# A change to a kernel

A Trainium2 kernel in Tile for eight cores. Each change is traced through the code before it is run; then its result is given, and at the end why.

## The inputs

From the reference program:

~~~python
kernel_name = 'mk_audio_tower_d1_tok_audfeat768_r4_da238d'
~~~

The reference program's inputs, by name, type and shape, before any split over the cores:

~~~text
x: bfloat16 [64, 256, 192]
L0_tok_W_w: bfloat16 [192, 192]
L0_tok_W_b: bfloat16 [192]
L0_tok_b: bfloat16 [192]
L0_tok_V_w: bfloat16 [1, 192]
L0_tok_V_b: bfloat16 [1]
L0_tok_P_w: bfloat16 [192, 192]
L0_tok_P_b: bfloat16 [192]
L0_attn_basis_w: bfloat16 [64, 192]
L0_attn_core: bfloat16 [64, 64]
L0_attn_head_residual: bfloat16 [12, 64, 64]
L0_attn_value_w: bfloat16 [192, 192]
L0_attn_value_b: bfloat16 [192]
L0_ffn_gate_weight: bfloat16 [8, 192]
L0_ffn_gate_bias: bfloat16 [8]
L0_ffn_w1: bfloat16 [8, 128, 192]
L0_ffn_w2: bfloat16 [8, 192, 128]
L0_ffn_w3: bfloat16 [8, 128, 192]
L0_ffn_sw1: bfloat16 [128, 192]
L0_ffn_sw2: bfloat16 [192, 128]
L0_ffn_sw3: bfloat16 [128, 192]
~~~

## The kernel

This version passes the check below.

~~~python
import concourse.bass as bass
import concourse.tile as tile
from concourse import mybir
from concourse.libnrt import (
    PhysicalAddress,
    get_dma_mask_from_physical,
    logical_to_physical_core_id,
)
F32 = mybir.dt.float32
BF = mybir.dt.bfloat16
FH = mybir.dt.float16
AF = mybir.ActivationFunctionType
OP = mybir.AluOpType
AX = mybir.AxisListType
NB = 8
P = 127
D = 192
NH = 12
E = 9
EPS = 1e-5
def input_shard_spec():
    every = ("core_a", "core_b", "hbm")
    return {
        "x": (every, None, None),
        "L0_ffn_w1": (every, None, None),
        "L0_ffn_w3": (every, None, None),
        "L0_ffn_w2": (every, None, None),
    }
def _gather_route(arm):
    me = arm.logical % 8
    dst = logical_to_physical_core_id(arm.logical - me, arm.node_id_4, trn_type="TRN2")
    src = logical_to_physical_core_id(arm.logical, arm.node_id_4, trn_type="TRN2")
    pa = PhysicalAddress.from_phys(dst)
    return me, pa.rid, pa.pnc, get_dma_mask_from_physical(src, dst)
def kernel(tc, ins, outs):
    nc = tc.nc
    out = outs[0][:]
    ins = {k: v[:] for k, v in ins.items()}
    with (
        tc.tile_pool(name="const", bufs=1) as cp,
        tc.tile_pool(name="work", bufs=2) as wp,
        tc.tile_pool(name="small", bufs=3) as sp,
        tc.tile_pool(name="ps", bufs=1, space=bass.MemoryType.PSUM) as ps,
    ):
        _body(tc, nc, ins, out, cp, wp, sp, ps)
def _body(tc, nc, ins, out, cp, wp, sp, ps):
    V, S, G, T, SY = nc.vector, nc.scalar, nc.gpsimd, nc.tensor, nc.sync
    nbufs = {"s": 4, "c": 2, "m": 2}
    def small(tag, dtype=F32):
        return ps.tile([128, 512] if dtype == F32 else [128, 1024], dtype, name=tag, tag=tag, bufs=nbufs[tag])
    x = ins["x"]
    xt = cp.tile([128, NB, 2, D], BF, name="xt")
    xs = cp.tile([128, NB, 2, D], BF, name="xs")
    W1 = cp.tile([128, 192], BF, name="W1")
    W1x = cp.tile([128, 192], BF, name="W1x")
    W2z = cp.tile([128, 192], BF, name="W2z")
    W2y = cp.tile([128, 192], BF, name="W2y")
    BDn = cp.tile([128, 128], BF, name="BDn")
    Ww = ins["L0_tok_W_w"]
    ident = cp.tile([128, 128], BF, name="ident")
    G.memset(ident[:], 0.0)
    G.affine_select(out=ident[:], in_=ident[:], compare_op=OP.not_equal, fill=1.0, base=0,
                    pattern=[[-1, 128]], channel_multiplier=1)
    idh = cp.tile([128, 128], FH, name="idh")
    G.tensor_copy(out=idh[:], in_=ident[:])
    V.memset(W2z[64:128, :], 0.0)
    V.memset(W2y[0:64, :], 0.0)
    S.dma_start(out=W1[:], in_=Ww[0:128, :])
    S.dma_start(out=W2z[0:64, :], in_=Ww[128:192, :])
    for b0, n in ((0, 2), (2, 2), (4, 4)):
        if b0 == 4:
            SY.dma_start(out=W2y[64:128, :], in_=Ww[128:192, :])
        SY.dma_start(out=xt[:, b0:b0 + n], in_=x[b0:b0 + n].rearrange("b (j l) f -> j b l f", l=2))
    vec = cp.tile([128, 2, 3], BF, name="vec")
    srcs = (ins["L0_tok_W_b"], ins["L0_tok_b"], ins["L0_tok_V_w"][0])
    for k in range(3):
        S.dma_start(out=vec[:, 0, k:k + 1], in_=srcs[k][0:128].unsqueeze(1))
    for k in range(3):
        for l in range(2):
            G.dma_start(out=vec[64 * l:64 * l + 64, 1, k:k + 1], in_=srcs[k][128:192].unsqueeze(1))
    vb_bc = cp.tile([128, 1], BF, name="vbb")
    G.dma_start(out=vb_bc[:], in_=ins["L0_tok_V_b"].partition_broadcast(128))
    bas = cp.tile([64, D], BF, name="bas")
    SY.dma_start(out=bas[:], in_=ins["L0_attn_basis_w"][:, :])
    val = cp.tile([96, 2, D], BF, name="val")
    SY.dma_start(out=val[:], in_=ins["L0_attn_value_w"].rearrange("(c p) f -> p c f", p=96))
    Paug = cp.tile([96, 2, 193], BF, name="Paug")
    SY.dma_start(out=Paug[:, :, 0:192], in_=ins["L0_tok_P_w"].rearrange("(c p) f -> p c f", p=96))
    SY.dma_start(out=Paug[:, :, 192:193], in_=ins["L0_tok_P_b"].rearrange("(c p one) -> p c one", p=96, one=1))
    core = cp.tile([64, 64], BF, name="core")
    SY.dma_start(out=core[:], in_=ins["L0_attn_core"][:, :])
    hr = cp.tile([64, NH, 64], BF, name="hr")
    SY.dma_start(out=hr[:], in_=ins["L0_attn_head_residual"].rearrange("h r s -> r h s"))
    for h in range(2):
        b0 = 4 * h
        SY.dma_start(out=xs[0:P, b0:b0 + 4],
                     in_=x[b0:b0 + 4, 2:256, :].rearrange("b (j l) f -> j b l f", l=2))
    vbias = cp.tile([128, D], BF, name="vbias")
    SY.dma_start(out=vbias[:], in_=ins["L0_attn_value_b"].partition_broadcast(128))
    gw = cp.tile([8, D], BF, name="gw")
    SY.dma_start(out=gw[:], in_=ins["L0_ffn_gate_weight"][:, :])
    gbias = cp.tile([128, 8], BF, name="gbias")
    SY.dma_start(out=gbias[:], in_=ins["L0_ffn_gate_bias"].partition_broadcast(128))
    w13 = cp.tile([128, 2, 2, D], BF, name="w13")
    w2n = cp.tile([96, 2, 2, 128], BF, name="w2n")
    for k, (n1, n3, n2) in enumerate((("L0_ffn_w1", "L0_ffn_w3", "L0_ffn_w2"), ("L0_ffn_sw1", "L0_ffn_sw3", "L0_ffn_sw2"))):
        a1, a3, a2 = ((ins[n][0] if k == 0 else ins[n]) for n in (n1, n3, n2))
        SY.dma_start(out=w13[:, k, 0, :], in_=a1)
        SY.dma_start(out=w13[:, k, 1, :], in_=a3)
        SY.dma_start(out=w2n[:, k], in_=a2.rearrange("(c p) i -> p c i", p=96))
    WT = cp.tile([128, 6, 128], BF, name="WT")
    WA, WB, BD = WT[:, 0:3], WT[:, 3:5], WT[:, 5]
    biasT = cp.tile([128, 2], F32, name="biasT")
    Vc = cp.tile([128, 3], BF, name="Vc")
    warm = cp.tile([128, 512], BF, name="warm")
    def fill(n):
        wps = small("m")
        for _ in range(n):
            T.matmul(wps[:], lhsT=warm[:, 0:128], rhs=warm[:], start=True, stop=True, skip_group_check=True)
    def prep_tok():
        V.memset(warm[:], 0.0)
        fill(8)
        V.memset(W1x[:], 0.0)
        V.memset(BDn[:], 0.0)
        V.memset(Vc[:], 0.0)
        V.tensor_copy(out=W1x[:, 64:128], in_=W1[:, 128:192])
    def prep_w():
        pw = small("m", BF)
        V.tensor_copy(out=BDn[0:64, 0:64], in_=W2z[0:64, 128:192])
        V.tensor_copy(out=BDn[64:128, 64:128], in_=W2y[64:128, 128:192])
        fill(1)
        for k, m in enumerate((W1[:, 0:128], W2z[:, 0:128], W2y[:, 0:128], W1x[:, 64:192], W1x[:, 0:128], BDn[:])):
            T.transpose(pw[:, 128 * k:128 * k + 128], m, ident[:])
        V.tensor_copy(out=WT[:].rearrange("p a n -> p (a n)"), in_=pw[:, 0:768])
    def prep_vec():
        V.tensor_tensor(out=biasT[:], in0=vec[:, :, 0], in1=vec[:, :, 1], op=OP.add)
    def prep_vc():
        V.tensor_copy(out=Vc[:, 0:1], in_=vec[:, 0, 2:3])
        for l in range(2):
            V.tensor_copy(out=Vc[64 * l:64 * l + 64, 1 + l:2 + l], in_=vec[64 * l:64 * l + 64, 1, 2:3])
    xTa = cp.tile([128, 2, 2, 512], BF, name="xTa")
    xTb = cp.tile([128, 2, 512], BF, name="xTb")
    A1 = cp.tile([128, 2, 2, 512], BF, name="A1")
    A2 = cp.tile([128, 2, 512], BF, name="A2")
    w = cp.tile([128, NB, 4], F32, name="w")
    B = cp.tile([128, NB, 4, P], FH, name="B")
    attT = cp.tile([128, 2, NB * P], FH, name="attT")
    G.memset(attT[96:97, 1, :], 1.0)
    xc = [wp.tile([128, 4, 2, 64], BF, name="xc", tag="xc") for _ in range(2)]
    def tok_x(h):
        for q in (0, 2):
            i = V.tensor_copy(out=xc[h][:, q:q + 2], in_=xt[:, 4 * h + q:4 * h + q + 2, :, 128:192])
        return i
    def tok_a(h):
        ta, tb = small("s", BF), small("s", BF)
        for q in range(4):
            T.transpose(tb[:, q * 128:q * 128 + 128], xt[:, 4 * h + q, 1, 0:128], ident[:])
        S.copy(out=xTb[:, h, :], in_=tb[:, 0:512])
        for q in range(4):
            T.transpose(ta[:, q * 128:q * 128 + 128], xt[:, 4 * h + q, 0, 0:128], ident[:])
            T.transpose(ta[:, 512 + q * 128:640 + q * 128], xc[h][:, q].rearrange("p l f -> p (l f)"), ident[:])
        return V.tensor_copy(out=xTa[:, h].rearrange("p l n -> p (l n)"), in_=ta[:])
    def tok_b(h):
        for l in range(2):
            a = small("s")
            T.matmul(a[:], lhsT=WA[:, 0, :], rhs=(xTb[:, h, :] if l else xTa[:, h, 0, :]), start=True, stop=False)
            T.matmul(a[:], lhsT=WB[:, l, :], rhs=xTa[:, h, 1, :], start=False, stop=True)
            S.activation(out=A1[:, h, l, :], in_=a[:], func=AF.Tanh, bias=biasT[:, 0:1])
        a2 = small("s")
        T.matmul(a2[:], lhsT=WA[:, 1, :], rhs=xTa[:, h, 0, :], start=True, stop=False)
        T.matmul(a2[:], lhsT=WA[:, 2, :], rhs=xTb[:, h, :], start=False, stop=False)
        T.matmul(a2[:], lhsT=BD[:], rhs=xTa[:, h, 1, :], start=False, stop=True)
        S.activation(out=A2[:, h], in_=a2[:], func=AF.Tanh, bias=biasT[:, 1:2])
    def tok_c(h):
        sc = small("c")
        for q in range(4):
            for s in range(2):
                c0 = q * 4 + 2 * s
                n0 = q * 128 + s
                T.matmul(sc[0:P, c0:c0 + 2], lhsT=A2[:, h, n0:n0 + P], rhs=Vc[:, 1:3], start=True, stop=False, skip_group_check=True)
                for l in range(2):
                    mm = T.matmul(sc[0:P, c0 + l:c0 + l + 1], lhsT=A1[:, h, l, n0:n0 + P], rhs=Vc[:, 0:1], start=False, stop=True, skip_group_check=True)
        return mm, sc
    def tok_s(h, sc):
        s4 = sp.tile([128, 4, 4], F32, name="s4")
        V.tensor_scalar(out=s4[0:P].rearrange("p a b -> p (a b)"), in0=sc[0:P, 0:16], scalar1=vb_bc[0:P], scalar2=None, op0=OP.add)
        mx = sp.tile([128, 4], F32, name="mx4")
        V.tensor_reduce(out=mx[0:P], in_=s4[0:P], axis=AX.X, op=OP.max)
        V.tensor_tensor(out=s4[0:P], in0=s4[0:P], in1=mx[0:P].unsqueeze(2).to_broadcast([P, 4, 4]), op=OP.subtract)
        e4 = sp.tile([128, 4, 4], F32, name="e4")
        S.activation(out=e4[0:P], in_=s4[0:P], func=AF.Exp)
        z4 = sp.tile([128, 4], F32, name="z4")
        V.tensor_reduce(out=z4[0:P], in_=e4[0:P], axis=AX.X, op=OP.add)
        r4 = sp.tile([128, 4], F32, name="r4")
        V.reciprocal(out=r4[0:P], in_=z4[0:P])
        V.tensor_tensor(out=w[0:P, 4 * h:4 * h + 4, :], in0=e4[0:P], in1=r4[0:P].unsqueeze(2).to_broadcast([P, 4, 4]), op=OP.mult)
        for q in range(4):
            b = 4 * h + q
            if q >= 2 and h == 0:
                V.tensor_tensor(out=B[0:P, b], in0=idh[0:P, 0:P].unsqueeze(1).to_broadcast([P, 4, P]),
                                in1=w[0:P, b, :].unsqueeze(2).to_broadcast([P, 4, P]), op=OP.mult)
                continue
            G.affine_select(out=B[0:P, b], in_=w[0:P, b, :].unsqueeze(2).to_broadcast([P, 4, P]),
                            compare_op=OP.is_equal, fill=0.0, base=0, pattern=[[0, 4], [-1, P]], channel_multiplier=1)
    def tok_d(h):
        at = [small("s"), small("s")]
        for q in range(4):
            b = 4 * h + q
            for c in range(2):
                for k in range(4):
                    src = (xt if k < 2 else xs)[0:P, b, k % 2, 96 * c:96 * c + 96]
                    mm = T.matmul(at[c][0:96, q * P:q * P + P], lhsT=src, rhs=B[0:P, b, k, :], start=(k == 0), stop=(k == 3))
        return at
    def tok_e(h, at):
        V.tensor_copy(out=attT[0:96, 0, h * 508:h * 508 + 508], in_=at[0][0:96, 0:508])
        S.copy(out=attT[0:96, 1, h * 508:h * 508 + 508], in_=at[1][0:96, 0:508])
    R = cp.tile([96, 2, 512], FH, name="R")
    Wall = cp.tile([128, 2, 512], FH, name="Wall")
    Mh = cp.tile([128, NH, 64], BF, name="Mh")
    basc = cp.tile([64, D], FH, name="basc")
    valc = cp.tile([96, 2, D], FH, name="valc")
    G.memset(R[:, :, 0:192], 0.0)
    for c in range(2):
        G.tensor_copy(out=R[:, c, 96 * c:96 * c + 96], in_=ident[0:96, 0:96])
    def prep_proj():
        bm = sp.tile([64, 1], F32, name="bm")
        V.tensor_reduce(out=bm[:], in_=bas[:], axis=AX.X, op=OP.add)
        V.tensor_scalar(out=bm[:], in0=bm[:], scalar1=1.0 / D, scalar2=None, op0=OP.mult)
        V.tensor_scalar(out=basc[:], in0=bas[:], scalar1=bm[:], scalar2=None, op0=OP.subtract)
        vm = sp.tile([96, 2], F32, name="vm")
        V.tensor_reduce(out=vm[:], in_=val[:], axis=AX.X, op=OP.add)
        V.tensor_scalar(out=vm[:], in0=vm[:], scalar1=1.0 / D, scalar2=None, op0=OP.mult)
        for c in range(2):
            V.tensor_scalar(out=valc[:, c, :], in0=val[:, c, :], scalar1=vm[:, c:c + 1], scalar2=None, op0=OP.subtract)
    def prep_r():
        rp = small("m", FH)
        for c in range(2):
            o = c * 256
            T.transpose(rp[0:96, o:o + 64], basc[:, 96 * c:96 * c + 96], idh[0:64, 0:64])
            for c2 in range(2):
                T.transpose(rp[0:96, o + 64 + 96 * c2:o + 160 + 96 * c2], valc[:, c2, 96 * c:96 * c + 96], idh[0:96, 0:96])
        rv = rp[0:96, 0:512].rearrange("p (c n) -> p c n", c=2)
        S.copy(out=R[:, :, 192:256], in_=rv[:, :, 0:64])
        S.copy(out=R[:, :, 256:512], in_=rv[:, :, 0:256])
    def prep_wall():
        for c in range(2):
            m = 96 if c == 0 else 97
            wq = small("m")
            for k in range(2):
                T.matmul(wq[0:m, :], lhsT=Paug[:, k, 96 * c:96 * c + m], rhs=R[:, k, :], start=(k == 0), stop=(k == 1))
            S.copy(out=Wall[0:m, c, :], in_=wq[0:m, :])
    hs = cp.tile([64, 64], F32, name="hs")
    def prep_hs():
        V.tensor_reduce(out=hs[:], in_=hr[:].rearrange("p h s -> p s h"), axis=AX.X, op=OP.add)
    def prep_head():
        G.memset(Mh[64:128], 0.0)
        cm = sp.tile([64, 64], F32, name="cm")
        V.tensor_tensor(out=cm[:], in0=core[:], in1=hs[:], op=OP.subtract)
        V.tensor_scalar(out=cm[:], in0=cm[:], scalar1=1.0 / (8 * NH), scalar2=None, op0=OP.mult)
        V.scalar_tensor_tensor(out=Mh[0:64], in0=hr[:], scalar=0.125, in1=cm[:].unsqueeze(1).to_broadcast([64, NH, 64]),
                               op0=OP.mult, op1=OP.add)
    hl = cp.tile([128, NB, 512], F32, name="hl")
    vaug = cp.tile([128, NB, NH, 17], BF, name="vaug")
    G.memset(vaug[:, :, :, 16:17], 1.0)
    latd = cp.tile([128, NB, 128], BF, name="latd")
    latEO = cp.tile([128, 2, NB * P], BF, name="latEO")
    G.memset(latEO[:], 0.0)
    Qs = cp.tile([128, 6, NB * P], BF, name="Qs")
    mhalf = cp.tile([128, 1], F32, name="mhalf")
    G.memset(mhalf[:], -0.5)
    def rstd_of(st, n):
        mv = sp.tile([128, 2], F32, name="mv")
        V.bn_aggr(out=mv[0:P], in_=st[0:P])
        rs = sp.tile([128, 1], F32, name="rs")
        ve = sp.tile([128, 1], F32, name="ve")
        V.tensor_scalar(out=ve[0:P], in0=mv[0:P, 1:2], scalar1=EPS, scalar2=None, op0=OP.add)
        G.tensor_tensor(out=rs[0:P], in0=ve[0:P], in1=mhalf[0:P], op=OP.pow)
        return mv, rs
    def proj_mm(h):
        for q in range(4):
            b = 4 * h + q
            pj = small("s")
            T.matmul(pj[0:P, :], lhsT=attT[0:96, 0, b * P:b * P + P], rhs=Wall[0:96, 0, :], start=True, stop=False)
            T.matmul(pj[0:P, :], lhsT=attT[0:97, 1, b * P:b * P + P], rhs=Wall[0:97, 1, :], start=False, stop=True)
            S.copy(out=hl[0:P, b, :], in_=pj[0:P, :])
    def proj_st(h):
        mv = sp.tile([128, 4, 2], F32, name="mvp")
        for q in range(4):
            b = 4 * h + q
            st = sp.tile([128, 6], F32, name="st")
            V.bn_stats(out=st[0:P], in_=hl[0:P, b, 0:192])
            V.bn_aggr(out=mv[0:P, q, :], in_=st[0:P])
        return mv
    def proj_rs(h, mv):
        ve = sp.tile([128, 4], F32, name="vep")
        rs = sp.tile([128, 4], F32, name="rsp")
        V.tensor_scalar(out=ve[0:P], in0=mv[0:P, :, 1], scalar1=EPS, scalar2=None, op0=OP.add)
        G.tensor_tensor(out=rs[0:P], in0=ve[0:P], in1=mhalf[0:P].to_broadcast([P, 4]), op=OP.pow)
        return rs
    def proj_ld(h, rs):
        for q in range(4):
            b = 4 * h + q
            V.tensor_scalar(out=latd[0:P, b, :], in0=hl[0:P, b, 192:320], scalar1=rs[0:P, q:q + 1], scalar2=None, op0=OP.mult)
    def proj_v(h, rs):
        for q in range(4):
            b = 4 * h + q
            V.scalar_tensor_tensor(out=vaug[0:P, b, :, 0:16], in0=hl[0:P, b, 320:512].rearrange("p (h e) -> p h e", h=NH),
                                   scalar=rs[0:P, q:q + 1], in1=vbias[0:P].rearrange("p (h e) -> p h e", h=NH), op0=OP.mult, op1=OP.add)
    def proj_lat(h):
        lt = small("c" if h == 0 else "m", BF)
        for q in range(4):
            T.transpose(lt[:, q * 128:q * 128 + P], latd[0:P, 4 * h + q, :], ident[0:P, 0:P])
        hh = slice(h * 508, h * 508 + 508)
        lv = lt[:, 0:512].rearrange("p (q n) -> p q n", q=4)[:, :, 0:P]
        V.tensor_copy(out=latEO[0:64, 0, hh].rearrange("p (q n) -> p q n", q=4), in_=lv[0:64])
        V.tensor_copy(out=latEO[64:128, 1, hh].rearrange("p (q n) -> p q n", q=4), in_=lv[64:128])
    def proj_q(h, prs):
        hh = slice(h * 508, h * 508 + 508)
        for pr in prs:
            qp = small("s" if h == 0 else "m")
            T.matmul(qp[:, 0:508], lhsT=Mh[:, 2 * pr:2 * pr + 2, :], rhs=latEO[:, 0, hh], start=True, stop=True)
            if pr % 2:
                S.copy(out=Qs[:, pr, hh], in_=qp[:, 0:508])
            else:
                V.tensor_copy(out=Qs[:, pr, hh], in_=qp[:, 0:508])
    h2 = cp.tile([128, NB, D], F32, name="h2")
    xn2 = cp.tile([128, NB, D], FH, name="xn2")
    exs, cxs = {}, {}
    def score(b, g):
        bs = slice(b * P, b * P + P)
        ex = wp.tile([128, 2, 381], BF, name="ex", bufs=4)
        for par in range(2):
            sT = small("s")
            T.matmul(sT[0:P, 0:381], lhsT=latEO[:, par, bs], rhs=Qs[:, 3 * g:3 * g + 3, bs], start=True, stop=True)
            S.activation(out=ex[0:P, par, :], in_=sT[0:P, 0:381], func=AF.Exp)
        exs[b, g] = ex
    def ctx(b, g):
        if g == 0:
            cxs[b] = small("c")
        cx, ex = cxs[b], exs.pop((b, g))
        for par in range(2):
            for u in range(3):
                hd = 2 * (3 * g + u) + par
                T.matmul(cx[0:P, hd * 17:hd * 17 + 17], lhsT=ex[0:P, par, u * P:u * P + P], rhs=vaug[0:P, b, hd, :],
                         start=True, stop=True, skip_group_check=True)
    def fin(b):
        cx = cxs.pop(b)
        cv = cx[0:P, 0:204].rearrange("p (h e) -> p h e", h=NH)
        rz = sp.tile([128, NH], F32, name="rz")
        V.reciprocal(out=rz[0:P], in_=cv[:, :, 16])
        cn = sp.tile([128, NH, 16], F32, name="cn")
        V.tensor_tensor(out=cn[0:P], in0=cv[:, :, 0:16], in1=rz[0:P].unsqueeze(2).to_broadcast([P, NH, 16]), op=OP.mult)
        G.tensor_tensor(out=h2[0:P, b, :], in0=cn[0:P].rearrange("p h e -> p (h e)"), in1=hl[0:P, b, 0:192], op=OP.add)
        if b % 2 == 0:
            return
        mv = sp.tile([128, 2, 2], F32, name="mv")
        for u in range(2):
            st = sp.tile([128, 6], F32, name="st")
            V.bn_stats(out=st[0:P], in_=h2[0:P, b - 1 + u, :])
            V.bn_aggr(out=mv[0:P, u, :], in_=st[0:P])
        ve = sp.tile([128, 2], F32, name="ve")
        V.tensor_scalar(out=ve[0:P], in0=mv[0:P, :, 1], scalar1=EPS, scalar2=None, op0=OP.add)
        rs = sp.tile([128, 2], F32, name="rs")
        G.tensor_tensor(out=rs[0:P], in0=ve[0:P], in1=mhalf[0:P].to_broadcast([P, 2]), op=OP.pow)
        for u in range(2):
            V.tensor_scalar(out=xn2[0:P, b - 1 + u, :], in0=h2[0:P, b - 1 + u, :], scalar1=mv[0:P, u, 0:1], scalar2=rs[0:P, u:u + 1],
                            op0=OP.subtract, op1=OP.mult)
    WF = 704
    wown = [cp.tile([128, WF], BF, name=f"wown{k}") for k in range(2)]
    wexp = cp.tile([128, 8, WF], BF, name="wexp")
    def w13T(e, wh, c):
        o = (wh * 2 + c) * 128
        return wexp[:, e, o:o + 128] if e < 8 else wown[1][:, o:o + 128]
    def w2T(e):
        return wexp[:, e, 512:704] if e < 8 else wown[1][:, 512:704]
    gT = cp.tile([96, 2, 8], BF, name="gT")
    def prep_gw():
        pg = small("m", BF)
        for c in range(2):
            T.transpose(pg[0:96, 8 * c:8 * c + 8], gw[:, 96 * c:96 * c + 96], ident[0:8, 0:8])
        V.tensor_copy(out=gT[:], in_=pg[0:96, 0:16].rearrange("p (c e) -> p c e", c=2))
    def pad_w():
        for k in range(2):
            G.memset(wown[k][96:128, 0:512], 0.0)
    def prep_w13(k):
        pt = small("m", BF)
        for wh in range(2):
            for c in range(2):
                o = (wh * 2 + c) * 128
                T.transpose(pt[0:96, o:o + 128], w13[:, k, wh, 96 * c:96 * c + 96], ident[:])
        for c in range(2):
            T.transpose(pt[:, 512 + 96 * c:608 + 96 * c], w2n[:, k, c, :], ident[0:96, 0:96])
        S.copy(out=wown[k][0:96, 0:512], in_=pt[0:96, 0:512])
        S.copy(out=wown[k][:, 512:704], in_=pt[:, 512:704])
    selb = cp.tile([128, 8], F32, name="selb")
    tie = cp.tile([128, 8], F32, name="tie")
    def prep_gate():
        for e in range(8):
            G.memset(tie[:, e:e + 1], -2e-7 * e)
        G.tensor_tensor(out=selb[:], in0=gbias[:], in1=tie[:], op=OP.add)
    cwT_d = nc.dram_tensor("cwT_d", [2, 32, P], BF)
    pieces = ((0, 4), (4, 3), (7, 1))
    stages = [nc.dram_tensor(f"stage{k}", [8, n, P, D], BF)[:] for k, (_, n) in enumerate(pieces)]
    osb = cp.tile([128, NB, D], BF, name="osb")
    cwb = cp.tile([128, 2, 4, 8, P], BF, name="cwb")
    def ffn_norm(h, res):
        xp = small("m", FH)
        for c in range(2):
            for q in range(4):
                T.transpose(xp[0:96, c * 512 + q * 128:c * 512 + q * 128 + P], xn2[0:P, 4 * h + q, 96 * c:96 * c + 96], idh[0:P, 0:P])
        xnT = xnTs[h]
        V.tensor_copy(out=xnT[0:96].rearrange("p c (q n) -> p c q n", q=4),
                      in_=xp[0:96, :].rearrange("p (c q n) -> p c q n", c=2, q=4)[:, :, :, 0:P])
        res.append(xnT)
        yield
        lg = small("m")
        for q in range(4):
            for c in range(2):
                T.matmul(lg[0:P, 8 * q:8 * q + 8], lhsT=xnT[0:96, c, q * P:q * P + P], rhs=gT[:, c, :], start=(c == 0), stop=(c == 1))
        th = sp.tile([128, 32], F32, name="th")
        S.activation(out=th[0:P], in_=lg[0:P, 0:32], func=AF.Tanh, scale=0.5)
        yield
        sg = sp.tile([128, 4, 8], F32, name="sg")
        V.tensor_scalar(out=sg[0:P].rearrange("p a b -> p (a b)"), in0=th[0:P], scalar1=0.5, scalar2=0.5, op0=OP.mult, op1=OP.add)
        sv = sp.tile([128, 4, 8], F32, name="sv")
        V.tensor_tensor(out=sv[0:P], in0=sg[0:P], in1=selb[0:P].unsqueeze(1).to_broadcast([P, 4, 8]), op=OP.add)
        gs = sp.tile([128, 4, 8], F32, name="gs")
        V.memset(gs[0:P, :, 4:8], -1e30)
        svp = sv[0:P].rearrange("p a (g k) -> p a g k", k=2)
        V.tensor_tensor(out=gs[0:P, :, 0:4], in0=svp[:, :, :, 0], in1=svp[:, :, :, 1], op=OP.add)
        m8 = sp.tile([128, 4, 8], F32, name="m8")
        for q in range(4):
            V.max(out=m8[0:P, q, :], in_=gs[0:P, q, :])
        gm = sp.tile([128, 4, 4], F32, name="gm")
        V.tensor_tensor(out=gm[0:P], in0=gs[0:P, :, 0:4], in1=m8[0:P, :, 1:2].to_broadcast([P, 4, 4]), op=OP.is_lt)
        ms = sp.tile([128, 4, 8], F32, name="ms")
        V.scalar_tensor_tensor(out=ms[0:P].rearrange("p a (g k) -> p (a g) k", k=2),
                               in0=gm[0:P].rearrange("p a g -> p (a g)").unsqueeze(2).to_broadcast([P, 16, 2]),
                               scalar=-1e30, in1=sv[0:P].rearrange("p a (g k) -> p (a g) k", k=2), op0=OP.mult, op1=OP.add)
        m9 = sp.tile([128, 4, 8], F32, name="m9")
        for q in range(4):
            V.max(out=m9[0:P, q, :], in_=ms[0:P, q, :])
        sel = sp.tile([128, 4, 8], F32, name="sel")
        V.tensor_tensor(out=sel[0:P], in0=ms[0:P], in1=m9[0:P, :, 1:2].to_broadcast([P, 4, 8]), op=OP.is_ge)
        V.tensor_tensor(out=sel[0:P], in0=sel[0:P], in1=sg[0:P], op=OP.mult)
        sm = sp.tile([128, 4], F32, name="sm")
        V.tensor_reduce(out=sm[0:P], in_=sel[0:P], axis=AX.X, op=OP.add)
        V.tensor_scalar(out=sm[0:P], in0=sm[0:P], scalar1=1e-6, scalar2=None, op0=OP.add)
        rc = sp.tile([128, 4], F32, name="rc")
        V.reciprocal(out=rc[0:P], in_=sm[0:P])
        cw = sp.tile([128, 4, 8], BF, name="cw")
        V.tensor_tensor(out=cw[0:P], in0=sel[0:P], in1=rc[0:P].unsqueeze(2).to_broadcast([P, 4, 8]), op=OP.mult)
        yield
        ct = small("m", BF)
        T.transpose(ct[0:32, 0:P], cw[0:P].rearrange("p a b -> p (a b)"), ident[0:P, 0:P])
        cs = sp.tile([32, P], BF, name="cs")
        V.tensor_copy(out=cs[:], in_=ct[0:32, 0:P])
        SY.dma_start(out=cwT_d[h], in_=cs[:])
        SY.dma_start(out=cwb[:, h].rearrange("p a e n -> p (a e n)"),
                     in_=cwT_d[h].rearrange("a n -> (a n)").partition_broadcast(128))
    xnTs = [cp.tile([128, 2, 508], FH, name=f"xnT{h}") for h in range(2)]
    def pad_x(h):
        G.memset(xnTs[h][96:128], 0.0)
    ggs = [cp.tile([128, E, 508], BF, name=f"gg{h}") for h in range(2)]
    def ffn_up(h, xnT, e):
        gg = ggs[h]
        hp = [small("s"), small("s")]
        for wh in range(2):
            for c in range(2):
                T.matmul(hp[wh][:, 0:508], lhsT=w13T(e, wh, c), rhs=xnT[:, c, :], start=(c == 0), stop=(c == 1))
        sl = wp.tile([128, 508], BF, name="sl", bufs=3)
        S.activation(out=sl[:], in_=hp[0][:, 0:508], func=AF.Silu)
        if e % 2:
            h3 = wp.tile([128, 508], BF, name="h3", bufs=3)
            S.copy(out=h3[:], in_=hp[1][:, 0:508])
            V.tensor_tensor(out=gg[:, e, :], in0=h3[:], in1=sl[:], op=OP.mult)
        else:
            V.tensor_tensor(out=gg[:, e, :], in0=hp[1][:, 0:508], in1=sl[:], op=OP.mult)
    def ffn_cw(h, e):
        g4 = ggs[h][:, e, :].rearrange("p (a n) -> p a n", a=4)
        V.tensor_tensor(out=g4, in0=g4, in1=cwb[:, h, :, e, :], op=OP.mult)
    def ffn_down(h):
        gg = ggs[h]
        for q0, nq in (((0, 2), (2, 2)) if h == 0 else ((0, 2), (2, 1), (3, 1))):
            y = small("c")
            for u in range(nq):
                q = q0 + u
                for i, e in enumerate([8, 0, 1, 2, 3, 4, 5, 6, 7]):
                    T.matmul(y[0:P, u * D:u * D + D], lhsT=gg[:, e, q * P:q * P + P], rhs=w2T(e), start=(i == 0), stop=(i == 8))
            b0 = 4 * h + q0
            V.tensor_tensor(out=osb[0:P, b0:b0 + nq].rearrange("p a d -> p (a d)"), in0=y[0:P, 0:nq * D],
                            in1=h2[0:P, b0:b0 + nq].rearrange("p a d -> p (a d)"), op=OP.add)
    ov = out.rearrange("(r b) p d -> r p b d", b=NB)
    def send(cc, k):
        b0, n_b = pieces[k]
        stage = stages[k]
        hb = slice(b0, b0 + n_b)
        for arm in tc.SwitchCoreId([mybir.EngineType.Pool, mybir.EngineType.SP], n=256):
            me, rid, pnc, mask = _gather_route(arm)
            if me == 0:
                n = 0
                for r in range(1, 8):
                    src = logical_to_physical_core_id(arm.logical + r, arm.node_id_4, trn_type="TRN2")
                    n += bin(get_dma_mask_from_physical(src, int(arm) % 128)).count("1")
                cc.wait_entry_barrier(synchronizes=[stage])
                cc.wait_inc(cc.sems[k], n, acquire=[stage])
                of = out.rearrange("(r b) p d -> r b (p d)", b=NB)
                sf = stage.rearrange("r b p d -> r b (p d)")
                SY.dma_start(out=of[1:8, hb].rearrange("r b n -> r (b n)").rearrange("r (u n) -> r u n", u=16),
                            in_=sf[1:8].rearrange("r b n -> r (b n)").rearrange("r (u n) -> r u n", u=16))
            else:
                cc.remote_dma(stage[me].rearrange("b p d -> p b d"), osb[0:P, hb, :], remote_sem=cc.sems[k],
                              pid=pnc, routing_id=rid, dma_engine_mask=mask)
        SY.dma_start(out=ov[0, :, hb], in_=osb[0:P, hb])
    with tc.manual_schedule(engines={mybir.EngineType.PE, mybir.EngineType.DVE, mybir.EngineType.Activation, mybir.EngineType.Pool}):
        prep_tok()
        tok_x(0)
        prep_w()
        tok_a(0)
        prep_vec()
        fill(2)
        tok_x(1)
        prep_vc()
        tok_b(0)
        prep_proj()
        tok_a(1)
        prep_r()
        mm, sc_0 = tok_c(0)
        tok_s(0, sc_0)
        pad_w()
        tok_b(1)
        prep_hs()
        prep_wall()
        mm, sc_1 = tok_c(1)
        at_0 = tok_d(0)
        prep_w13(0)
        tok_s(1, sc_1)
        tok_e(0, at_0)
        proj_mm(0)
        prep_head()
        mv_0 = proj_st(0)
        rs_0 = proj_rs(0, mv_0)
        at_1 = tok_d(1)
        tok_e(1, at_1)
        prep_gw()
        proj_ld(0, rs_0)
        proj_lat(0)
        proj_q(0, range(6))
        proj_mm(1)
        prep_w13(1)
        mv_1 = proj_st(1)
        rs_1 = proj_rs(1, mv_1)
        proj_v(0, rs_0)
        proj_ld(1, rs_1)
        pad_x(0)
        pad_x(1)
    prep_gate()
    with tc.collective(replica_groups=[list(range(8))], shared_outs=[wexp[:], *stages], sems=4) as cc:
        cc.remote_dma_broadcast_einops(wexp[:], wown[0][:], remote_sem=cc.sems[3], repeat="R p f -> S p R f")
        xn_0, xn_1 = [], []
        n0, n1 = ffn_norm(0, xn_0), ffn_norm(1, xn_1)
        extra = {0: lambda: proj_lat(1), 2: lambda: proj_q(1, range(3)),
                 4: lambda: proj_q(1, range(3, 6)), 6: lambda: proj_v(1, rs_1),
                 9: lambda: cc.wait_inc(cc.sems[3], 16, acquire=[wexp[:]]),
                 11: lambda: next(n0), 13: lambda: next(n0)}
        with tc.manual_schedule(engines={mybir.EngineType.PE}):
            items = [(b, g) for b in range(NB) for g in range(2)]
            score(*items[0])
            score(*items[1])
            for i, (b, g) in enumerate(items):
                if i in extra:
                    extra[i]()
                if i + 2 < 16:
                    score(*items[i + 2])
                ctx(b, g)
                if g == 1:
                    fin(b)
            with tc.high_priority():
                next(n0)
            for e in (8, 0, 1, 2):
                ffn_up(0, xn_0[0], e)
            next(n1)
            ffn_up(0, xn_0[0], 3)
            with tc.high_priority():
                next(n0, None)
            next(n1)
            ffn_up(0, xn_0[0], 4)
            with tc.high_priority():
                next(n1)
            for e in (5, 6, 7):
                ffn_up(0, xn_0[0], e)
            for e in range(8):
                ffn_cw(0, e)
            ffn_up(1, xn_1[0], 8)
            with tc.high_priority():
                next(n1, None)
            ffn_up(1, xn_1[0], 0)
            ffn_up(1, xn_1[0], 1)
            ffn_down(0)
            send(cc, 0)
            for e in range(2, 8):
                ffn_up(1, xn_1[0], e)
                ffn_cw(1, e - 2)
            ffn_cw(1, 6)
            ffn_cw(1, 7)
            ffn_down(1)
        for k in range(1, 3):
            send(cc, k)
~~~

## The check

Each version is built for the chip and then run in the instruction-level simulator with its race detector on. The run must end, and the outputs must be finite and agree with the reference within bounds. A version can fail by a data race, a semaphore race, a deadlock, NaN or inf, wrong values, a read of memory that it has not written, or a refusal by the build. The simulator fills memory that was never written with NaN and refuses most reads of bytes that still belong to an earlier tile. Tile gives a tile its slot at its first write; tiles of one tag take their slots in the order in which the code first writes them, while other ready work may be reordered; a deadlock over slots is found when the kernel is built.

## Change 1, to the kernel above

~~~diff
--- before.py
+++ after.py
@@ -219,6 +219,7 @@
     Mh = cp.tile([128, NH, 64], BF, name="Mh")
     basc = cp.tile([64, D], FH, name="basc")
     valc = cp.tile([96, 2, D], FH, name="valc")
+    G.memset(Mh[64:128], 0.0)
     G.memset(R[:, :, 0:192], 0.0)
     for c in range(2):
         G.tensor_copy(out=R[:, c, 96 * c:96 * c + 96], in_=ident[0:96, 0:96])
@@ -253,7 +254,6 @@
     def prep_hs():
         V.tensor_reduce(out=hs[:], in_=hr[:].rearrange("p h s -> p s h"), axis=AX.X, op=OP.add)
     def prep_head():
-        G.memset(Mh[64:128], 0.0)
         cm = sp.tile([64, 64], F32, name="cm")
         V.tensor_tensor(out=cm[:], in0=core[:], in1=hs[:], op=OP.subtract)
         V.tensor_scalar(out=cm[:], in0=cm[:], scalar1=1.0 / (8 * NH), scalar2=None, op0=OP.mult)
@@ -276,36 +276,40 @@
         V.tensor_scalar(out=ve[0:P], in0=mv[0:P, 1:2], scalar1=EPS, scalar2=None, op0=OP.add)
         G.tensor_tensor(out=rs[0:P], in0=ve[0:P], in1=mhalf[0:P], op=OP.pow)
         return mv, rs
-    def proj_mm(h):
-        for q in range(4):
+    def proj_mm(h, qs=range(4), tag="s", ev=None):
+        for q in qs:
             b = 4 * h + q
-            pj = small("s")
+            pj = small(tag)
             T.matmul(pj[0:P, :], lhsT=attT[0:96, 0, b * P:b * P + P], rhs=Wall[0:96, 0, :], start=True, stop=False)
             T.matmul(pj[0:P, :], lhsT=attT[0:97, 1, b * P:b * P + P], rhs=Wall[0:97, 1, :], start=False, stop=True)
-            S.copy(out=hl[0:P, b, :], in_=pj[0:P, :])
-    def proj_st(h):
-        mv = sp.tile([128, 4, 2], F32, name="mvp")
-        for q in range(4):
-            b = 4 * h + q
-            st = sp.tile([128, 6], F32, name="st")
-            V.bn_stats(out=st[0:P], in_=hl[0:P, b, 0:192])
-            V.bn_aggr(out=mv[0:P, q, :], in_=st[0:P])
-        return mv
-    def proj_rs(h, mv):
-        ve = sp.tile([128, 4], F32, name="vep")
-        rs = sp.tile([128, 4], F32, name="rsp")
-        V.tensor_scalar(out=ve[0:P], in0=mv[0:P, :, 1], scalar1=EPS, scalar2=None, op0=OP.add)
-        G.tensor_tensor(out=rs[0:P], in0=ve[0:P], in1=mhalf[0:P].to_broadcast([P, 4]), op=OP.pow)
-        return rs
-    def proj_ld(h, rs):
-        for q in range(4):
-            b = 4 * h + q
-            V.tensor_scalar(out=latd[0:P, b, :], in0=hl[0:P, b, 192:320], scalar1=rs[0:P, q:q + 1], scalar2=None, op0=OP.mult)
-    def proj_v(h, rs):
-        for q in range(4):
-            b = 4 * h + q
-            V.scalar_tensor_tensor(out=vaug[0:P, b, :, 0:16], in0=hl[0:P, b, 320:512].rearrange("p (h e) -> p h e", h=NH),
-                                   scalar=rs[0:P, q:q + 1], in1=vbias[0:P].rearrange("p (h e) -> p h e", h=NH), op0=OP.mult, op1=OP.add)
+            if ev == "V":
+                V.tensor_copy(out=hl[0:P, b, :], in_=pj[0:P, :])
+            else:
+                S.copy(out=hl[0:P, b, :], in_=pj[0:P, :])
+    mvp = cp.tile([128, NB, 2], F32, name="mvp")
+    vep = cp.tile([128, NB], F32, name="vep")
+    rsp = cp.tile([128, NB], F32, name="rsp")
+    def proj_st(b):
+        st = sp.tile([128, 6], F32, name="st")
+        V.bn_stats(out=st[0:P], in_=hl[0:P, b, 0:192])
+        V.bn_aggr(out=mvp[0:P, b, :], in_=st[0:P])
+    def proj_rs(b0):
+        bs = slice(b0, b0 + 2)
+        V.tensor_scalar(out=vep[0:P, bs], in0=mvp[0:P, bs, 1], scalar1=EPS, scalar2=None, op0=OP.add)
+        G.tensor_tensor(out=rsp[0:P, bs], in0=vep[0:P, bs], in1=mhalf[0:P].to_broadcast([P, 2]), op=OP.pow)
+    def proj_ld(b, eng):
+        eng.tensor_scalar(out=latd[0:P, b, :], in0=hl[0:P, b, 192:320], scalar1=rsp[0:P, b:b + 1], scalar2=None, op0=OP.mult)
+    vtmp = cp.tile([128, D], F32, name="vtmp")
+    def proj_v(b, eng):
+        o = vaug[0:P, b, :, 0:16]
+        i = hl[0:P, b, 320:512].rearrange("p (h e) -> p h e", h=NH)
+        if eng is V:
+            V.scalar_tensor_tensor(out=o, in0=i, scalar=rsp[0:P, b:b + 1], in1=vbias[0:P].rearrange("p (h e) -> p h e", h=NH),
+                                   op0=OP.mult, op1=OP.add)
+        else:
+            G.tensor_scalar(out=vtmp[0:P], in0=hl[0:P, b, 320:512], scalar1=rsp[0:P, b:b + 1], scalar2=None, op0=OP.mult)
+            G.tensor_tensor(out=o, in0=vtmp[0:P].rearrange("p (h e) -> p h e", h=NH),
+                            in1=vbias[0:P].rearrange("p (h e) -> p h e", h=NH), op=OP.add)
     def proj_lat(h):
         lt = small("c" if h == 0 else "m", BF)
         for q in range(4):
@@ -334,6 +338,40 @@
             T.matmul(sT[0:P, 0:381], lhsT=latEO[:, par, bs], rhs=Qs[:, 3 * g:3 * g + 3, bs], start=True, stop=True)
             S.activation(out=ex[0:P, par, :], in_=sT[0:P, 0:381], func=AF.Exp)
         exs[b, g] = ex
+    def score_max(b, g):
+        bs = slice(b * P, b * P + P)
+        ex = wp.tile([128, 2, 381], BF, name="ex", bufs=4)
+        for par in range(2):
+            sc = small("s")
+            for u in range(3):
+                T.matmul(sc[0:P, u * P:u * P + P], lhsT=Qs[:, 3 * g + u, bs], rhs=latEO[:, par, bs], start=True, stop=True,
+                         skip_group_check=True)
+            sv = sc[0:P, 0:381].rearrange("p (u m) -> p u m", u=3)
+            mx = sp.tile([128, 3], F32, name="gmx", bufs=1)
+            V.tensor_reduce(out=mx[0:P], in_=sv, axis=AX.X, op=OP.max)
+            df = sp.tile([128, 3, P], F32, name="gdf", bufs=1)
+            V.tensor_tensor(out=df[0:P], in0=sv, in1=mx[0:P].unsqueeze(2).to_broadcast([P, 3, P]), op=OP.subtract)
+            pe = sp.tile([128, 3, P], BF, name="gpe", bufs=1)
+            S.activation(out=pe[0:P], in_=df[0:P], func=AF.Exp)
+            pt = small("m", BF)
+            for u in range(3):
+                T.transpose(pt[0:P, u * 128:u * 128 + P], pe[0:P, u, :], ident[0:P, 0:P])
+            V.tensor_copy(out=ex[0:P, par, :].rearrange("p (u n) -> p u n", u=3),
+                          in_=pt[0:P, 0:384].rearrange("p (u n) -> p u n", u=3)[:, :, 0:P])
+        exs[b, g] = ex
+    rzs = cp.tile([128, NB, NH], F32, name="rzs")
+    ones = cp.tile([128, 1], BF, name="ones")
+    G.memset(ones[:], 1.0)
+    flag = cp.tile([1, 1], mybir.dt.int32, name="flag")
+    def guard():
+        cl = sp.tile([128, NB * NH], F32, name="cl", bufs=1)
+        rv = rzs[0:P].rearrange("p b h -> p (b h)")
+        V.tensor_scalar(out=cl[0:P], in0=rv, scalar1=1e-25, scalar2=1e25, op0=OP.max, op1=OP.min)
+        bad = sp.tile([128, NB * NH], BF, name="bad", bufs=1)
+        V.tensor_tensor(out=bad[0:P], in0=cl[0:P], in1=rv, op=OP.not_equal)
+        cnt = small("m")
+        T.matmul(cnt[0:1, 0:NB * NH], lhsT=ones[0:P], rhs=bad[0:P], start=True, stop=True)
+        V.tensor_reduce(out=flag[:], in_=cnt[0:1, 0:NB * NH], axis=AX.X, op=OP.max)
     def ctx(b, g):
         if g == 0:
             cxs[b] = small("c")
@@ -343,28 +381,26 @@
                 hd = 2 * (3 * g + u) + par
                 T.matmul(cx[0:P, hd * 17:hd * 17 + 17], lhsT=ex[0:P, par, u * P:u * P + P], rhs=vaug[0:P, b, hd, :],
                          start=True, stop=True, skip_group_check=True)
-    def fin(b):
+    def fin_a(b):
         cx = cxs.pop(b)
         cv = cx[0:P, 0:204].rearrange("p (h e) -> p h e", h=NH)
-        rz = sp.tile([128, NH], F32, name="rz")
+        rz = rzs[:, b, :]
         V.reciprocal(out=rz[0:P], in_=cv[:, :, 16])
         cn = sp.tile([128, NH, 16], F32, name="cn")
         V.tensor_tensor(out=cn[0:P], in0=cv[:, :, 0:16], in1=rz[0:P].unsqueeze(2).to_broadcast([P, NH, 16]), op=OP.mult)
         G.tensor_tensor(out=h2[0:P, b, :], in0=cn[0:P].rearrange("p h e -> p (h e)"), in1=hl[0:P, b, 0:192], op=OP.add)
-        if b % 2 == 0:
-            return
-        mv = sp.tile([128, 2, 2], F32, name="mv")
-        for u in range(2):
-            st = sp.tile([128, 6], F32, name="st")
-            V.bn_stats(out=st[0:P], in_=h2[0:P, b - 1 + u, :])
-            V.bn_aggr(out=mv[0:P, u, :], in_=st[0:P])
-        ve = sp.tile([128, 2], F32, name="ve")
-        V.tensor_scalar(out=ve[0:P], in0=mv[0:P, :, 1], scalar1=EPS, scalar2=None, op0=OP.add)
-        rs = sp.tile([128, 2], F32, name="rs")
-        G.tensor_tensor(out=rs[0:P], in0=ve[0:P], in1=mhalf[0:P].to_broadcast([P, 2]), op=OP.pow)
-        for u in range(2):
-            V.tensor_scalar(out=xn2[0:P, b - 1 + u, :], in0=h2[0:P, b - 1 + u, :], scalar1=mv[0:P, u, 0:1], scalar2=rs[0:P, u:u + 1],
-                            op0=OP.subtract, op1=OP.mult)
+    mv2 = cp.tile([128, NB, 2], F32, name="mv2")
+    ve2 = cp.tile([128, NB], F32, name="ve2")
+    rs2 = cp.tile([128, NB], F32, name="rs2")
+    def fin_b(b):
+        st = sp.tile([128, 6], F32, name="st")
+        V.bn_stats(out=st[0:P], in_=h2[0:P, b, :])
+        V.bn_aggr(out=mv2[0:P, b, :], in_=st[0:P])
+        V.tensor_scalar(out=ve2[0:P, b:b + 1], in0=mv2[0:P, b, 1:2], scalar1=EPS, scalar2=None, op0=OP.add)
+        G.tensor_tensor(out=rs2[0:P, b:b + 1], in0=ve2[0:P, b:b + 1], in1=mhalf[0:P], op=OP.pow)
+    def fin_c(b):
+        V.tensor_scalar(out=xn2[0:P, b, :], in0=h2[0:P, b, :], scalar1=mv2[0:P, b, 0:1], scalar2=rs2[0:P, b:b + 1],
+                        op0=OP.subtract, op1=OP.mult)
     WF = 704
     wown = [cp.tile([128, WF], BF, name=f"wown{k}") for k in range(2)]
     wexp = cp.tile([128, 8, WF], BF, name="wexp")
@@ -390,6 +426,8 @@
                 T.transpose(pt[0:96, o:o + 128], w13[:, k, wh, 96 * c:96 * c + 96], ident[:])
         for c in range(2):
             T.transpose(pt[:, 512 + 96 * c:608 + 96 * c], w2n[:, k, c, :], ident[0:96, 0:96])
+        return pt
+    def prep_w13_ev(k, pt):
         S.copy(out=wown[k][0:96, 0:512], in_=pt[0:96, 0:512])
         S.copy(out=wown[k][:, 512:704], in_=pt[:, 512:704])
     selb = cp.tile([128, 8], F32, name="selb")
@@ -431,6 +469,7 @@
         m8 = sp.tile([128, 4, 8], F32, name="m8")
         for q in range(4):
             V.max(out=m8[0:P, q, :], in_=gs[0:P, q, :])
+        yield
         gm = sp.tile([128, 4, 4], F32, name="gm")
         V.tensor_tensor(out=gm[0:P], in0=gs[0:P, :, 0:4], in1=m8[0:P, :, 1:2].to_broadcast([P, 4, 4]), op=OP.is_lt)
         ms = sp.tile([128, 4, 8], F32, name="ms")
@@ -479,17 +518,16 @@
     def ffn_cw(h, e):
         g4 = ggs[h][:, e, :].rearrange("p (a n) -> p a n", a=4)
         V.tensor_tensor(out=g4, in0=g4, in1=cwb[:, h, :, e, :], op=OP.mult)
-    def ffn_down(h):
+    def ffn_down(h, q0, nq):
         gg = ggs[h]
-        for q0, nq in (((0, 2), (2, 2)) if h == 0 else ((0, 2), (2, 1), (3, 1))):
-            y = small("c")
-            for u in range(nq):
-                q = q0 + u
-                for i, e in enumerate([8, 0, 1, 2, 3, 4, 5, 6, 7]):
-                    T.matmul(y[0:P, u * D:u * D + D], lhsT=gg[:, e, q * P:q * P + P], rhs=w2T(e), start=(i == 0), stop=(i == 8))
-            b0 = 4 * h + q0
-            V.tensor_tensor(out=osb[0:P, b0:b0 + nq].rearrange("p a d -> p (a d)"), in0=y[0:P, 0:nq * D],
-                            in1=h2[0:P, b0:b0 + nq].rearrange("p a d -> p (a d)"), op=OP.add)
+        y = small("c")
+        for u in range(nq):
+            q = q0 + u
+            for i, e in enumerate([8, 0, 1, 2, 3, 4, 5, 6, 7]):
+                T.matmul(y[0:P, u * D:u * D + D], lhsT=gg[:, e, q * P:q * P + P], rhs=w2T(e), start=(i == 0), stop=(i == 8))
+        b0 = 4 * h + q0
+        V.tensor_tensor(out=osb[0:P, b0:b0 + nq].rearrange("p a d -> p (a d)"), in0=y[0:P, 0:nq * D],
+                        in1=h2[0:P, b0:b0 + nq].rearrange("p a d -> p (a d)"), op=OP.add)
     ov = out.rearrange("(r b) p d -> r p b d", b=NB)
     def send(cc, k):
         b0, n_b = pieces[k]
@@ -512,7 +550,25 @@
                 cc.remote_dma(stage[me].rearrange("b p d -> p b d"), osb[0:P, hb, :], remote_sem=cc.sems[k],
                               pid=pnc, routing_id=rid, dma_engine_mask=mask)
         SY.dma_start(out=ov[0, :, hb], in_=osb[0:P, hb])
-    with tc.manual_schedule(engines={mybir.EngineType.PE, mybir.EngineType.DVE, mybir.EngineType.Activation, mybir.EngineType.Pool}):
+    def redo():
+        for b in range(NB):
+            for g in range(2):
+                score_max(b, g)
+                ctx(b, g)
+            fin_a(b)
+            fin_b(b)
+            fin_c(b)
+        for h in range(2):
+            xn = []
+            for _ in ffn_norm(h, xn):
+                pass
+            for e in EO if h == 0 else EO[:2]:
+                ffn_up(h, xn[0], e)
+                if h == 0 and e < 8:
+                    ffn_cw(h, e)
+    EO = (8, 0, 1, 2, 3, 4, 5, 6, 7)
+    four = {mybir.EngineType.PE, mybir.EngineType.DVE, mybir.EngineType.Activation, mybir.EngineType.Pool}
+    with tc.manual_schedule(engines=four):
         prep_tok()
         tok_x(0)
         prep_w()
@@ -528,81 +584,114 @@
         mm, sc_0 = tok_c(0)
         tok_s(0, sc_0)
         pad_w()
+        pad_x(0)
         tok_b(1)
         prep_hs()
+        prep_head()
         prep_wall()
         mm, sc_1 = tok_c(1)
         at_0 = tok_d(0)
-        prep_w13(0)
         tok_s(1, sc_1)
         tok_e(0, at_0)
+        pt0 = prep_w13(0)
         proj_mm(0)
-        prep_head()
-        mv_0 = proj_st(0)
-        rs_0 = proj_rs(0, mv_0)
+        for b in range(4):
+            proj_st(b)
+            if b % 2:
+                proj_rs(b - 1)
         at_1 = tok_d(1)
+        prep_w13_ev(0, pt0)
         tok_e(1, at_1)
+        pt1 = prep_w13(1)
+        for b in range(4):
+            proj_ld(b, V)
+        pad_x(1)
+        proj_lat(0)
+        prep_w13_ev(1, pt1)
+        proj_q(0, range(6))
         prep_gw()
-        proj_ld(0, rs_0)
-        proj_lat(0)
-        proj_q(0, range(6))
-        proj_mm(1)
-        prep_w13(1)
-        mv_1 = proj_st(1)
-        rs_1 = proj_rs(1, mv_1)
-        proj_v(0, rs_0)
-        proj_ld(1, rs_1)
-        pad_x(0)
-        pad_x(1)
     prep_gate()
     with tc.collective(replica_groups=[list(range(8))], shared_outs=[wexp[:], *stages], sems=4) as cc:
         cc.remote_dma_broadcast_einops(wexp[:], wown[0][:], remote_sem=cc.sems[3], repeat="R p f -> S p R f")
         xn_0, xn_1 = [], []
         n0, n1 = ffn_norm(0, xn_0), ffn_norm(1, xn_1)
-        extra = {0: lambda: proj_lat(1), 2: lambda: proj_q(1, range(3)),
-                 4: lambda: proj_q(1, range(3, 6)), 6: lambda: proj_v(1, rs_1),
-                 9: lambda: cc.wait_inc(cc.sems[3], 16, acquire=[wexp[:]]),
-                 11: lambda: next(n0), 13: lambda: next(n0)}
-        with tc.manual_schedule(engines={mybir.EngineType.PE}):
+        with tc.manual_schedule(engines=four):
             items = [(b, g) for b in range(NB) for g in range(2)]
+            proj_mm(1, [0], "m")
             score(*items[0])
+            proj_mm(1, [1], "m", "V")
             score(*items[1])
+            proj_v(0, V)
+            proj_st(4)
+            proj_v(1, V)
+            proj_st(5)
+            proj_rs(4)
+            proj_v(2, G)
+            proj_v(3, G)
+            pre = {0: lambda: proj_mm(1, [2], "m", "V"), 1: lambda: proj_mm(1, [3], "m", "V"),
+                   4: lambda: (proj_lat(1), proj_q(1, [0, 1])), 5: lambda: proj_q(1, [2, 3]), 6: lambda: proj_q(1, [4, 5]),
+                   11: lambda: next(n0), 12: lambda: next(n0), 13: lambda: next(n0), 14: lambda: next(n0), 15: lambda: next(n0, None)}
+            post = {0: lambda: proj_st(6), 1: lambda: (proj_st(7), proj_rs(6), proj_ld(4, V), proj_ld(5, V)),
+                    2: lambda: (proj_ld(6, V), proj_ld(7, V)),
+                    4: lambda: (proj_v(4, G), proj_v(5, G)), 6: lambda: (proj_v(6, G), proj_v(7, G)),
+                    13: lambda: cc.wait_inc(cc.sems[3], 16, acquire=[wexp[:]])}
             for i, (b, g) in enumerate(items):
-                if i in extra:
-                    extra[i]()
+                if i in pre:
+                    pre[i]()
                 if i + 2 < 16:
                     score(*items[i + 2])
                 ctx(b, g)
-                if g == 1:
-                    fin(b)
-            with tc.high_priority():
-                next(n0)
-            for e in (8, 0, 1, 2):
-                ffn_up(0, xn_0[0], e)
+                if i in post:
+                    post[i]()
+                if g == 0 and b > 0:
+                    fin_a(b - 1)
+                    if b > 1:
+                        fin_c(b - 2)
+                if g == 1 and b > 0:
+                    fin_b(b - 1)
+            ffn_up(0, xn_0[0], 8)
+            fin_a(7)
+            fin_c(6)
+            ffn_up(0, xn_0[0], 0)
+            ffn_cw(0, 0)
+            fin_b(7)
+            ffn_up(0, xn_0[0], 1)
+            ffn_cw(0, 1)
+            fin_c(7)
+            guard()
+            ffn_up(0, xn_0[0], 2)
             next(n1)
+            ffn_cw(0, 2)
             ffn_up(0, xn_0[0], 3)
-            with tc.high_priority():
-                next(n0, None)
             next(n1)
+            ffn_cw(0, 3)
             ffn_up(0, xn_0[0], 4)
-            with tc.high_priority():
-                next(n1)
-            for e in (5, 6, 7):
-                ffn_up(0, xn_0[0], e)
-            for e in range(8):
-                ffn_cw(0, e)
+            next(n1)
+            ffn_cw(0, 4)
+            ffn_up(0, xn_0[0], 5)
+            next(n1)
+            ffn_cw(0, 5)
+            ffn_up(0, xn_0[0], 6)
+            ffn_cw(0, 6)
+            ffn_up(0, xn_0[0], 7)
+            ffn_cw(0, 7)
+            next(n1, None)
             ffn_up(1, xn_1[0], 8)
-            with tc.high_priority():
-                next(n1, None)
             ffn_up(1, xn_1[0], 0)
+            bad = nc.values_load(flag[0:1, 0:1], min_val=0, max_val=128)
+            with tc.If(bad > 0):
+                redo()
+            ffn_down(0, 0, 2)
             ffn_up(1, xn_1[0], 1)
-            ffn_down(0)
+            ffn_down(0, 2, 2)
             send(cc, 0)
+            ffn_cw(1, 0)
+            ffn_cw(1, 1)
             for e in range(2, 8):
                 ffn_up(1, xn_1[0], e)
-                ffn_cw(1, e - 2)
-            ffn_cw(1, 6)
-            ffn_cw(1, 7)
-            ffn_down(1)
+                ffn_cw(1, e)
+            ffn_down(1, 0, 2)
+            ffn_down(1, 2, 1)
+            ffn_down(1, 3, 1)
         for k in range(1, 3):
             send(cc, k)
~~~

### Trace

1. Hunks in order.
- `G.memset(Mh[64:128], 0.0)` moves from `prep_head` to setup.
- `proj_mm` gains `qs`, `tag` and `ev`. `proj_st`, `proj_rs`, `proj_ld` and `proj_v` work per image or pair on new `mvp`, `vep`, `rsp`. A Pool path uses `vtmp`.
- `score_max`, `rzs`, `ones`, `flag` and `guard` are new, using tags "s" and "m".
- `fin` splits into `fin_a`, `fin_b`, `fin_c` with `mv2`, `ve2`, `rs2`.
- `prep_w13` returns `pt`; `prep_w13_ev` evacuates it.
- `ffn_norm` gets one more `yield`. `ffn_down` takes `q0, nq`.
- `redo` is new and runs under `tc.If(bad > 0)`.
- The first schedule is reordered. The second now fixes four engines and moves the wait on `cc.sems[3]` to trip 13.

2. `Mh`: are both halves written before `proj_q(0, range(6))`? Rows 64:128 come from the setup memset. Rows 0:64 come from `prep_head()`, now after `prep_hs()`, which writes `hs`. Both precede `proj_q`. Closed.

3. First schedule, tag "m" with 2 slots. `pt0 = prep_w13(0)` holds one slot through `proj_mm(0)` (tag "s") and `tok_d(1)` (two "s"). `prep_w13_ev(0, pt0)` follows, then `pt1`, then its evacuation after `proj_lat(0)`, which uses "c" for h == 0. No "m" request falls between a fill and its evacuation that needs a third slot. `proj_q(0)` uses "s", and `prep_gw` takes "m" after both are freed. For "s", the four `pj` tiles are drained by `S.copy` issued before `prep_w13_ev(0, pt0)` and `tok_e(1, at_1)` on ScalarE, so the two `at_1` tiles get slots. Does the longer hold make a cycle? No: every evacuation precedes the request that needs its slot.

4. Second schedule, projections for h=1. `proj_mm(1,[0],"m")` and `[1]` come before the loop; `[2]` is `pre[0]`, `[3]` is `pre[1]`. `proj_st(4)`, `proj_st(5)`, `proj_rs(4)` follow images 4 and 5. `post[0]` is `proj_st(6)`; `post[1]` is `proj_st(7)`, `proj_rs(6)`, `proj_ld(4)`, `proj_ld(5)`; `post[2]` loads 6 and 7. `pre[4]` transposes all four `latd` entries, written by then. `Qs` pairs 0-1, 2-3, 4-5 are written at `pre[4]`, `pre[5]`, `pre[6]`. Trip 6 calls `score(*items[8])` = (4,0) after `pre[6]`, so `Qs[:, 0:3]` for images 4..7 exists. Trip 7 reads pairs 3..5, also written. Closed.

5. `vaug`: trip 0 `ctx(0,0)` needs image 0, written by `proj_v(0, V)`; trips 2, 4 and 6 need images 1, 2, 3, written before the loop. Images 4 and 5 are written at `post[4]`, needed at trips 8 and 10; 6 and 7 at `post[6]`, needed at 12 and 14. The ones column has its own memset. The Pool path reads `hl`, `rsp`, `vbias` and `vtmp`, all SBUF, so the Trainium skill page on PSUM (GpSimd cannot touch PSUM) is respected. `vtmp` is a single buffer, reused by Pool on the same partitions; the GPSIMD page says each core owns its 16 partitions, so no cross-core read arises, and the tile dependency covers the rest.

6. The `fin` split. At g=0, b>0: `fin_a(b-1)`, then `fin_c(b-2)` if b>1. At g=1: `fin_b(b-1)`. Middle, b=5: trip 10 runs `fin_a(4)` and `fin_c(3)`; `fin_b(3)` ran at trip 9. Last: trip 15 runs `fin_b(6)`; after the loop come `fin_a(7)`, `fin_c(6)`, `fin_b(7)`, `fin_c(7)`. Does `next(n0)` at trip 11 see `xn2` for images 0..3? `fin_c(3)` was at trip 10, so yes. First `next(n1)` follows `fin_c(7)`, so images 4..7 are there.
Tag "c" has 2 slots: `ctx(b,0)` allocates while b-1 is live, and `fin_a(b-1)` comes before `ctx(b+1,0)`. `cxs[7]` is drained before any `ffn_down`. Closed.

7. Generators: four yields now make five segments. n0 advances at `pre` 11, 12, 13, 14 and finishes at 15 with `next(n0, None)`. n1 has four `next(n1)` and one `next(n1, None)`. Thus `cwb[:, 0]` is requested before `ffn_cw(0, 0)`, and `cwb[:, 1]` before `ffn_cw(1, 0)`. No StopIteration. Closed.

8. `wexp`: the wait is in `post[13]`; the first read, `ffn_up(0, xn_0[0], 0)`, follows the loop, and `ffn_up(0, ..., 8)` uses `wown[1]`. Could the wait block its own core's broadcast, now that Pool is in code order? The broadcast is traced before the loop and depends on `wown[0]`, complete after `prep_w13_ev(0, pt0)` and `pad_w`. Nothing after the wait feeds it. In `send(cc, 0)`, core 0 waits for the others' pieces, and nothing in the others' first piece needs core 0 after its broadcast. Pool has no later compute. Closed.

9. `guard`: `rzs` rows 0:P, all eight images, are written by `fin_a(0..7)`, each before `guard()`. `cl` is the clamp, and `bad` is 0 or 1 in BF16. The matmul contracts `ones[0:P]` with `bad[0:P]`, giving [1, 96] in one bank. `tensor_reduce` with max from PSUM to int32 `flag` is no sum, so no low-precision accumulation. A count up to 127 fits `max_val=128`. Rows of an in-range reciprocal equal their clamp exactly, so for ordinary scores the flag is 0; the softmax formula is unchanged from the passing code.

10. `redo` is still built. `score_max`: `sc` [127, 381] fp32 is 1524 bytes, one bank; in0 from PSUM, in1 SBUF, legal for VectorE (one PSUM input). `pt` slots start at u*128 with 127 read. The PSUM page warns that an odd-count 2-byte transpose zeroes the half-word after its last element; that is column 127 of each slot, sliced away by `[:, :, 0:P]`. `fin_a` pops what `ctx` put in. `ffn_up(1)` redoes experts 8 and 0, exactly those issued before the `If`; h=0 is redone with `ffn_cw`. `EO` is bound before the call. Live tiles across the branch: the `cp` tiles only; no PSUM tile is filled before and drained after. Whether `tc.If` under `manual_schedule` is accepted depends on builder code not printed. `values_load` reads `flag` after the reduce, its only writer.

11. Space: const tiles total roughly 159 KB, the work pool 14 KB, small tiles about 10 KB, plus about 4.5 KB of growth. That is under the roughly 208 KiB usable. PSUM stays 4+2+2 = 8 banks.

12. `ffn_down(0, 0, 2)` reads all nine `gg` entries; `ffn_cw(0, 7)` precedes it. `ffn_down(1, ...)` follows `ffn_cw(1, 7)`; expert 8 is unweighted as before. `osb` pieces match: piece 0 images 0..3, piece 1 images 4..6, piece 2 image 7.

13. Weighing: no fault was traced. The riskiest new access is the read of `flag` steering `tc.If`, closed by `V.tensor_reduce(out=flag[:], ...)` after all `rzs` writes. What remains is how the builder treats the branch inside the fixed schedule. The forecast is a pass.

Verdict before the run: it passes the check (chance of passing: 77 in 100).

### Result

The version passed the check.

## Why change 1 passed

A near version produced NaN or inf:

~~~text
concourse.bass_interp.WorkerFailure: Worker process crashed during simulation: 1 (exit code 1), 2 (exit code 1), 3 (exit code 1), 4 (exit code 1), 5 (exit code 1), 6 (exit code 1), 7 (exit code 1), 8 (exit code 1)
Worker 1 raised bass_rust.NonfiniteError: m_873 has 24384 nan elements, 25%
(The other workers' errors are in this exception's `raised`, and on stderr.)
~~~

From that version to this one:

~~~diff
--- before.py
+++ after.py
@@ -631,5 +631,5 @@
             pre = {0: lambda: proj_mm(1, [2], "m", "V"), 1: lambda: proj_mm(1, [3], "m", "V"),
                    4: lambda: (proj_lat(1), proj_q(1, [0, 1])), 5: lambda: proj_q(1, [2, 3]), 6: lambda: proj_q(1, [4, 5]),
-                   10: lambda: next(n0), 11: lambda: next(n0), 12: lambda: next(n0), 13: lambda: next(n0), 15: lambda: next(n0, None)}
+                   11: lambda: next(n0), 12: lambda: next(n0), 13: lambda: next(n0), 14: lambda: next(n0), 15: lambda: next(n0, None)}
             post = {0: lambda: proj_st(6), 1: lambda: (proj_st(7), proj_rs(6), proj_ld(4, V), proj_ld(5, V)),
                     2: lambda: (proj_ld(6, V), proj_ld(7, V)),
~~~

The split of `fin` is where the near version broke. Image 3 of `xn2` is now written by `fin_c(3)`, which the loop calls at trip 10 (b = 5, g = 0: `fin_c(b - 2)`), after the point where a `pre` entry of that trip would run; this version has none for trip 10. The first segment of `ffn_norm(0, xn_0)` transposes `xn2[0:P, 4 * h + q, ...]` for images 0 to 3. The entry `11: lambda: next(n0)` starts it one trip after that write.

The near version started it with `10: lambda: next(n0)`. In trip 10 the `pre` call precedes `fin_c(3)`, so the code reads image 3 before the line that writes it. Tile orders accesses as the code traces them, so nothing makes that read wait for the later write. The simulator's fill of unwritten memory with NaN then shows. The count agrees: 96 rows x 2 chunks x 127 columns = 24384, one of four images, hence 25% of the 97536 elements copied into `xnT[0:96]`. The message names only `m_873`, so that copy is the likely instruction. The rule comes from the code's order together with the check's stated NaN fill.

On a chip. No chip run of this version is shown, and a pass in the simulator leaves that open.

The trace in hindsight. The forecast was right. Step 6 decided it: it placed `fin_b(3)` at trip 9, `fin_c(3)` at trip 10 and the first `next(n0)` at trip 11, which is the very margin the near version lost. Step 10 left open whether the build takes `tc.If` inside the fixed schedule, and step 13 rested partly on that guess; the passing run settles that it builds. The printed result does not say whether the body of `redo` was entered. Step 13 names the read of `flag` as the riskiest access; the near version's failure points to the `xn2` read of step 6.

To carry over. When a per-image stage is split and delayed over loop trips, find the trip and the place within it where the last image's final piece is written, and check that the consumer of the whole group is called later in the code's order.
